# Last-step convolution order per image, chunk-level conv waits, and the rescheduled attention tail in a hand-synchronised conv plus attention kernel

A Trainium2 kernel in raw Bass, reviewed for correctness before it was run.

## The reference

~~~python
import numpy as np
import jax
import jax.numpy as jnp
def _softmax(x, axis=-1):
    return jax.nn.softmax(x, axis=axis)
def _gelu(x):
    return jax.nn.gelu(x, approximate=True)
def _silu(x):
    return jax.nn.silu(x)
def _sigmoid(x):
    return jax.nn.sigmoid(x)
def _layernorm(x, axis=-1, eps=1e-05):
    m = jnp.mean(x, axis=axis, keepdims=True)
    v = jnp.var(x, axis=axis, keepdims=True)
    return (x - m) / jnp.sqrt(v + eps)
def _scatter_add(tgt, idx, src, axis=0):
    return tgt.at[idx].add(src)
def _segment_sum(src, seg, n):
    return jax.ops.segment_sum(src, seg, n)
kernel_name = 'mk_conv_seq_d2_conv_nchw128_r2_b4e403'
def setup_inputs(seed: int=0):
    np.random.seed(seed)
    _w = jnp.asarray
    def _rec_inputs():
        import jax
        import jax.numpy as jnp
        _gk = jax.random.key(seed)
        x = -0.000125 + 0.9999 * jax.random.normal(jax.random.fold_in(_gk, 1), (16, 64, 64, 64), jnp.float32)
        return x
    x = _rec_inputs()
    def _L0_conv_setup():
        import jax, jax.numpy as jnp
        import numpy as np
        from jax import lax
        H_STEP = 1.0 / 3.0
        N_STEPS = 3
        def _conv(x, w):
            return lax.conv_general_dilated(x, w, window_strides=(1, 1), padding='SAME', dimension_numbers=('NCHW', 'OIHW', 'NCHW'))
        key = jax.random.key(seed)
        ks = jax.random.split(key, 5)
        B, C, H, W = (16, 64, 64, 64)
        fan_in = C * 9
        return {'x': jax.random.normal(ks[0], (B, C, H, W), dtype=jnp.float32), 'w1': jax.random.normal(ks[1], (C, C, 3, 3), dtype=jnp.float32) * (2.0 / fan_in) ** 0.5, 'b1': jax.random.normal(ks[2], (C,), dtype=jnp.float32) * 0.01, 'w2': jax.random.normal(ks[3], (C, C, 3, 3), dtype=jnp.float32) * (2.0 / fan_in) ** 0.5, 'b2': jax.random.normal(ks[4], (C,), dtype=jnp.float32) * 0.01}
    _L0_conv_all = _L0_conv_setup()
    _L0_conv_in = {k: v for k, v in _L0_conv_all.items() if k in ('w1', 'b1', 'w2', 'b2')}
    del _L0_conv_all
    def _L1_conv_setup():
        import jax, jax.numpy as jnp
        import numpy as np
        MIDC = 64
        HEADS = 8
        HEADC = MIDC // HEADS
        EPS = 1e-05
        def _ln(t, w, b):
            m = t.mean(-1, keepdims=True)
            s = jnp.std(t, axis=-1, ddof=1, keepdims=True)
            return w * ((t - m) / (s + EPS)) + b
        key = jax.random.key(seed)
        ks = jax.random.split(key, 8)
        B, C, H, W = (8, MIDC, 128, 128)
        s = 1.0 / np.sqrt(C)
        x = jax.random.normal(ks[0], (B, C, H, W), dtype=jnp.float32)
        qkv_w = jax.random.normal(ks[1], (3 * C, C), dtype=jnp.float32) * s
        o1_w = jax.random.normal(ks[2], (C, C), dtype=jnp.float32) * s
        o2_w = jax.random.normal(ks[3], (C, C), dtype=jnp.float32) * s
        kln_w = 1.0 + 0.1 * jax.random.normal(ks[4], (HEADS, 1, HEADC), dtype=jnp.float32)
        kln_b = 0.1 * jax.random.normal(ks[5], (HEADS, 1, HEADC), dtype=jnp.float32)
        vln_w = 1.0 + 0.1 * jax.random.normal(ks[6], (HEADS, 1, HEADC), dtype=jnp.float32)
        vln_b = 0.1 * jax.random.normal(ks[7], (HEADS, 1, HEADC), dtype=jnp.float32)
        return {'x': x, 'qkv_w': qkv_w, 'o1_w': o1_w, 'o2_w': o2_w, 'kln_w': kln_w, 'kln_b': kln_b, 'vln_w': vln_w, 'vln_b': vln_b}
    _L1_conv_all = _L1_conv_setup()
    _L1_conv_in = {k: v for k, v in _L1_conv_all.items() if k in ('qkv_w', 'o1_w', 'o2_w', 'kln_w', 'kln_b', 'vln_w', 'vln_b')}
    del _L1_conv_all
    return {'x': x, 'L0_conv_w1': _L0_conv_in['w1'], 'L0_conv_b1': _L0_conv_in['b1'], 'L0_conv_w2': _L0_conv_in['w2'], 'L0_conv_b2': _L0_conv_in['b2'], 'L1_conv_qkv_w': _L1_conv_in['qkv_w'], 'L1_conv_o1_w': _L1_conv_in['o1_w'], 'L1_conv_o2_w': _L1_conv_in['o2_w'], 'L1_conv_kln_w': _L1_conv_in['kln_w'], 'L1_conv_kln_b': _L1_conv_in['kln_b'], 'L1_conv_vln_w': _L1_conv_in['vln_w'], 'L1_conv_vln_b': _L1_conv_in['vln_b']}
def reference(x, L0_conv_w1, L0_conv_b1, L0_conv_w2, L0_conv_b2, L1_conv_qkv_w, L1_conv_o1_w, L1_conv_o2_w, L1_conv_kln_w, L1_conv_kln_b, L1_conv_vln_w, L1_conv_vln_b):
    import jax
    import jax.numpy as jnp
    def _L0_conv_ref(x, w1, b1, w2, b2):
        import jax, jax.numpy as jnp
        import numpy as np
        from jax import lax
        H_STEP = 1.0 / 3.0
        N_STEPS = 3
        def _conv(x, w):
            return lax.conv_general_dilated(x, w, window_strides=(1, 1), padding='SAME', dimension_numbers=('NCHW', 'OIHW', 'NCHW'))
        for _ in range(N_STEPS):
            t = jax.nn.relu(_conv(x, w1) + b1[None, :, None, None])
            x = x + H_STEP * (_conv(t, w2) + b2[None, :, None, None])
        return jax.nn.relu(x)
    def _L1_conv_ref(x, qkv_w, o1_w, o2_w, kln_w, kln_b, vln_w, vln_b):
        import jax, jax.numpy as jnp
        import numpy as np
        MIDC = 64
        HEADS = 8
        HEADC = MIDC // HEADS
        EPS = 1e-05
        def _ln(t, w, b):
            m = t.mean(-1, keepdims=True)
            s = jnp.std(t, axis=-1, ddof=1, keepdims=True)
            return w * ((t - m) / (s + EPS)) + b
        B, C, H, W = x.shape
        hc = C // HEADS
        N = H * W
        qkv = jnp.einsum('oc,bchw->bhwo', qkv_w, x)
        qkv = qkv.reshape(B, N, HEADS, 3 * hc).transpose(0, 2, 1, 3)
        q, k, v = jnp.split(qkv, 3, axis=-1)
        k = _ln(k, kln_w, kln_b)
        v = _ln(v, vln_w, vln_b)
        kv = jnp.einsum('bhnd,bhne->bhde', k, v) / N
        o = jnp.einsum('bhnd,bhde->bhne', q, kv)
        o = o.transpose(0, 2, 1, 3).reshape(B, H, W, C).transpose(0, 3, 1, 2)
        ret = o + x
        u = jnp.einsum('oc,bchw->bohw', o1_w, ret)
        u = jax.nn.gelu(u, approximate=False)
        u = jnp.einsum('oc,bchw->bohw', o2_w, u) + x
        return jax.nn.gelu(u, approximate=False)
    def _gn(v, G=32, eps=1e-05):
        B_, C_, H_, W_ = v.shape
        g = v.reshape(B_, G, C_ // G, H_, W_)
        m = jnp.mean(g, axis=(2, 3, 4), keepdims=True)
        s = jnp.var(g, axis=(2, 3, 4), keepdims=True)
        return ((g - m) / jnp.sqrt(s + eps)).reshape(v.shape)
    def _ln_c(v, eps=1e-06):
        m = jnp.mean(v, axis=1, keepdims=True)
        s = jnp.var(v, axis=1, keepdims=True)
        return (v - m) / jnp.sqrt(s + eps)
    def _ln_t(v, eps=1e-05):
        m = jnp.mean(v, axis=-1, keepdims=True)
        s = jnp.var(v, axis=-1, keepdims=True)
        return (v - m) / jnp.sqrt(s + eps)
    def _to_tokens(v):
        B_, C_, H_, W_ = v.shape
        return v.reshape(B_, C_, H_ * W_).transpose(0, 2, 1)
    def _from_tokens(t, like):
        B_, C_, H_, W_ = like.shape
        return t.transpose(0, 2, 1).reshape(B_, C_, H_, W_)
    x = _L0_conv_ref(x, L0_conv_w1, L0_conv_b1, L0_conv_w2, L0_conv_b2)
    x = _L1_conv_ref(x, L1_conv_qkv_w, L1_conv_o1_w, L1_conv_o2_w, L1_conv_kln_w, L1_conv_kln_b, L1_conv_vln_w, L1_conv_vln_b)
    return x
_drawn_inputs = setup_inputs
def setup_inputs(seed=0):
    import zlib
    import numpy as np
    out = dict(_drawn_inputs(seed))
    spreads = {}
    factors = {'L0_conv_b1': 8.0, 'L0_conv_b2': 8.0}
    for name, (base, spread) in spreads.items():
        noise = np.random.default_rng([zlib.crc32(name.encode()), seed]).standard_normal(out[name].shape)
        drawn = base * np.exp(spread * noise) if base else spread * noise
        out[name] = jnp.asarray(drawn.astype(out[name].dtype))
    for name, factor in factors.items():
        out[name] = (out[name] * factor).astype(out[name].dtype)
    return out
~~~

## The kernel before

This version passed the check below.

Parts that the change does not touch are left out, as marked.

~~~python
import concourse.bass as bass
from concourse import mybir
from contextlib import ExitStack
F32 = mybir.dt.float32
F32R = mybir.dt.float32r
ALU = mybir.AluOpType
ACT = mybir.ActivationFunctionType
AX = mybir.AxisListType
IMAGES, CH, ROWS, COLS = 16, 64, 64, 64
P = 2 * CH
PAIRS = IMAGES // 2
GROUPS = ROWS // 2
SKEWED = GROUPS + 1
PIX = GROUPS * COLS
STEPS = 3
H_STEP = 1.0 / 3.0
K = 3
PADDED = COLS + 2
BANK = 512
HEADS, HD = 8, 8
KV = 2 * CH
LN_EPS = 1e-5
ONE = CH + 1
BLOCKS = PIX // P
PER_BANK = BANK // (2 * KV)
PROJ = BLOCKS // PER_BANK
PX_BANK = 2 * PER_BANK
TAILS = PIX // BANK
SIZES = ((7, 7, 7, 6, 6), (8, 8, 8, 8))
SLOTS = [(k, k % 2, (k // 2) % 2, k // 4) for k in range(4 * STEPS)]
CHUNKS = [(slot, img, conv, step, sum(SIZES[conv][:n]), size)
          for slot, img, conv, step in SLOTS for n, size in enumerate(SIZES[conv])]
NC = len(CHUNKS)
SLOT_END = [sum(c[0] <= slot for c in CHUNKS) for slot in range(len(SLOTS))]
CONV_BANKS = 3
RING = 4
QUARTERS = 4
HALF = COLS // 2
def winograd(n):
    return CHUNKS[n][1] == 1 and CHUNKS[n][2] == 1
def made_by_dve(n):
    return CHUNKS[n % NC][1] == 1 or CHUNKS[n % NC][2] == 1
VALUES = sum(made_by_dve(n) for n in range(NC))
def value_number(n):
    return sum(made_by_dve(m) for m in range(n % NC + 1)) + n // NC * VALUES
def combined_number(n):
    return sum(c[0] == CHUNKS[n][0] for c in CHUNKS[:n]) % 2
UNITS = [1 + winograd(n) for n in range(NC)]
UNIT = [sum(UNITS[:n]) for n in range(NC)]
NU = sum(UNITS)
assert NU % CONV_BANKS == 0
DRAINS = 4
def last_use(n):
    mine = {(UNIT[n] + k) % DRAINS for k in range(UNITS[n])}
    before = [(m, UNIT[m % NC], UNITS[m % NC]) for m in range(n - NC, n)]
    return max(m for m, unit, units in before if mine & {(unit + k) % DRAINS for k in range(units)})
X_SPLIT = {42: (0, 0), 44: (0, 1), 46: (1, 0), 48: (1, 1)}
PROJECT, DEVIATION, INVERT, NORMALISE, OUTER, FOLD, UP, DOWN = (
    "project", "deviation", "invert", "normalise", "outer", "fold", "up", "down")
def steps(kind, img, *numbers):
    return [(kind, img, k) for k in numbers]
LATE = {n: [] for n in range(NC)}
for _kind, _img, _gaps in (
        (PROJECT, 0, (0, 0, 1, 1, 2, 2, 3, 3)), (DEVIATION, 0, (3, 5)), (INVERT, 0, (4, 6)),
        (NORMALISE, 0, (7, 9, 10, 10, 11, 11, 12, 12)), (OUTER, 0, (9, 10, 11, 11, 12, 12, 13, 13)),
        (FOLD, 0, (16, 18, 20, 22)),
        (PROJECT, 1, (14, 15, 18, 18, 19, 19, 20, 20)), (DEVIATION, 1, (20, 22)), (INVERT, 1, (21, 23)),
        (NORMALISE, 1, (22, 24, 26, 28, 28, 29, 29, 30)), (OUTER, 1, (24, 26, 28, 29, 29, 30, 30, 31)),
        (UP, 0, (25, 29, 31, 36)), (DOWN, 0, (27, 30, 36, 37)),
        (FOLD, 1, (32, 34, 36, 37)),
        (UP, 1, (39, 40, 41, 46)), (DOWN, 1, (40, 41, 46, 47))):
    for _k, _gap in enumerate(_gaps):
        LATE[_gap] += steps(_kind, _img, _k)
EARLY_LAST = {50: steps(PROJECT, 0, 0, 1, 2, 3),
              51: steps(PROJECT, 0, 4, 5, 6, 7) + steps(DEVIATION, 0, 0, 1),
              52: steps(INVERT, 0, 0) + steps(PROJECT, 1, 0, 1),
              53: steps(INVERT, 0, 1) + steps(NORMALISE, 0, 0, 1) + steps(PROJECT, 1, 2, 3)}
LAST = (steps(PROJECT, 1, 4, 5) + steps(NORMALISE, 0, 2, 3) + steps(OUTER, 0, 0, 1, 2, 3) + steps(DEVIATION, 1, 0)
        + steps(PROJECT, 1, 6, 7) + steps(NORMALISE, 0, 4, 5, 6, 7) + steps(OUTER, 0, 4, 5, 6, 7)
        + steps(DEVIATION, 1, 1) + steps(INVERT, 1, 0) + steps(FOLD, 0, 0) + steps(NORMALISE, 1, 0)
        + steps(FOLD, 0, 1) + steps(NORMALISE, 1, 1) + steps(FOLD, 0, 2) + steps(INVERT, 1, 1) + steps(FOLD, 0, 3)
        + steps(NORMALISE, 1, 2) + steps(UP, 0, 0) + steps(NORMALISE, 1, 3, 4) + steps(UP, 0, 1)
        + steps(NORMALISE, 1, 5) + steps(DOWN, 0, 0) + steps(NORMALISE, 1, 6) + steps(UP, 0, 2)
        + steps(NORMALISE, 1, 7) + steps(DOWN, 0, 1) + steps(OUTER, 1, *range(PROJ)) + steps(FOLD, 1, 0)
        + steps(UP, 0, 3) + steps(FOLD, 1, 1) + steps(DOWN, 0, 2) + steps(FOLD, 1, 2) + steps(DOWN, 0, 3)
        + steps(FOLD, 1, 3) + steps(UP, 1, 0, 1) + steps(DOWN, 1, 0) + steps(UP, 1, 2) + steps(DOWN, 1, 1)
        + steps(UP, 1, 3) + steps(DOWN, 1, 2, 3))
def ring_uses(todo):
    return [s for s in todo if s[0] in (PROJECT, UP, DOWN)]
RING_USES = ring_uses(sum(LATE.values(), []))
RING_LAST = ring_uses(sum(EARLY_LAST.values(), []) + LAST)
assert sorted(RING_USES) == sorted(RING_LAST)
assert len(RING_USES) % RING == 0
def i_is(i, value):
    return isinstance(i, int) and i == value
def conv_attention_kernel(nc, x, w1, b1, w2, b2, qkv_w, o1_w, o2_w, kln_w, kln_b, vln_w, vln_b, out):
    x_v = x.rearrange("(i k) c (j p) w -> i k p c j w", k=2, p=2)
    out_v = out.rearrange("(i k) c (j p) w -> i k p c j w", k=2, p=2)
    ctx = ExitStack()
    with ctx:
        def sb(name, shape, dt=F32):
            return ctx.enter_context(nc.sbuf_tensor(name, shape, dt))
        def sem(name):
            return ctx.enter_context(nc.semaphore(name))
        def pair_of(name, shape, dt=F32):
            return [sb(f"{name}{k}", shape, dt) for k in range(2)]
        x_in_both = sb("x_in", [P, BLOCKS * 2 * 2 * ONE])
        x_in = [x_in_both[:, PIX * k:PIX * (k + 1)].rearrange("p (j w) -> p j w", w=COLS) for k in range(2)]
        x_res = pair_of("x_res", [P, PIX])
        x_hi = pair_of("x_hi", [P, GROUPS, PADDED], F32R)
        x_lo = pair_of("x_lo", [P, GROUPS, PADDED], F32R)
        t_hi = sb("t_hi", [P, SKEWED, PADDED], F32R)
        t_lo = sb("t_lo", [P, SKEWED, PADDED], F32R)
# ... lines 114 to 162 left out
        banks = [ctx.enter_context(nc.psum_tensor(f"bank{k}", [P, BANK], F32)) for k in range(8)]
# ... lines 164 to 214 left out
        REST_DMAS = 3 + 3 + 4
        TAPS_AT, TRANSPOSE_AT, SPLIT_AT = {0: 1, 5: 2}, {1: 1, 6: 2}, {2: 1, 8: 2}
        @block.sync
        def _(sp):
            def load_half(i, k, half):
                groups = slice(16 * half, 16 * half + 16)
                for p in range(2):
                    sp.dma_start(x_in[k][CH * p:CH * p + CH, groups, :], x_v[i, k, p][:, groups, :]
                                 ).then_inc(x_loaded[k][half], 16)
            for half in range(2):
                load_half(0, 0, half)
            for p in range(2):
                sp.dma_start(b1_col[CH * p:CH * p + CH, :], b1.rearrange("(c a) -> c a", a=1)).then_inc(biases_in, 16)
                sp.dma_start(b2_col[CH * p:CH * p + CH, :], b2.rearrange("(c a) -> c a", a=1)).then_inc(biases_in, 16)
            for half in range(2):
                load_half(0, 1, half)
            sp.dma_start(w_raw[1], w2.rearrange("o c y x -> o (c y x)")).then_inc(w_in[1], 16)
            qkv_v = qkv_w.rearrange("(h t d) c -> t h d c", h=HEADS, t=3)
            for t, rows in enumerate((q_w[0:CH, :], kv_rows[0:CH, :], kv_rows[CH:P, :])):
                sp.dma_start(rows, qkv_v[t]).then_inc(rest_in, 16)
            sp.dma_start(o1_rows, o1_w).then_inc(rest_in, 16)
            for r in range(2):
                sp.dma_start(o_rows[:, r, :], o2_w).then_inc(rest_in, 16)
            for k, (w, b, mat) in enumerate(((kln_w, kln_b, k_affine), (vln_w, vln_b, v_affine))):
                sp.dma_start(ln_cols[:, k:k + 1], w.rearrange("h a d -> (h d) a")).then_inc(rest_in, 16)
                sp.dma_start(mat[CH:ONE, :], b.rearrange("h a d -> a (h d)")).then_inc(rest_in, 16)
            for k in range(2):
                sp.sem_inc(stored[k], 32)
            def load(i, k):
                sp.wait_ge(conv_out, i * NC + SLOT_END[2 + k])
                for half in range(2):
                    load_half(i + 1, k, half)
            def store(a, k, c):
                sp.wait_ge(y_ready, a * 2 * TAILS + k * TAILS + c + 1)
                for p in range(2):
                    sp.dma_start(out_v[a, k, p][:, c * 8:c * 8 + 8, :],
                                 y[c % 2][CH * p:CH * p + CH, :].rearrange("c (j w) -> c j w", w=COLS)
                                 ).then_inc(stored[c % 2], 16)
            def iteration(i, loads, stores):
                if loads:
                    load(i, 0)
                    load(i, 1)
                if stores:
                    for k in range(2):
                        for c in range(TAILS):
                            store(i - 1, k, c)
            iteration(0, True, False)
            with sp.Fori(1, PAIRS - 1) as i:
                iteration(i, True, True)
            iteration(PAIRS - 1, False, True)
            iteration(PAIRS, False, True)
            for k in range(2):
                sp.wait_ge(stored[k], 32 * (1 + IMAGES * TAILS // 2))
        @block.gpsimd
        def _(pool):
# ... lines 270 to 287 left out
        def _(act):
            act.dma_start(w_raw[0], w1.rearrange("o c y x -> o (c y x)")).then_inc(w_in[0], 16)
            def split_x_hi(i, k, half):
                groups = slice(16 * half, 16 * half + 16)
                act.wait_ge(x_loaded[k][half], 32 * (i + 1))
                nc.scalar.activation(x_hi[k][:, groups, 1:COLS + 1], x_in[k][:, groups, :], ACT.Copy
                                     ).then_inc(x_hi_split, 1)
            def split_w_hi(k):
                act.wait_ge(transposed, k + 1)
                for xx in range(K):
                    at = k * 2 * K + xx
                    nc.scalar.activation(w_hi[:, at:at + K + 1:K, :], w_ps(xx), ACT.Copy).then_inc(w_hi_written, 1)
            split_w_hi(0)
            for half in range(2):
# ... lines 302 to 309 left out
            def drain_conv(i, n):
                slot, img, conv, step, g0, size = CHUNKS[n]
                m = last_use(n)
                for part in range(UNITS[n]):
                    unit = UNIT[n] + part
                    act.wait_ge(conv_ready, i * NU + unit + 1)
                    if part == 0 and not (i_is(i, 0) and m < 0):
                        if made_by_dve(m):
                            act.wait_ge(value_made, i * VALUES + value_number(m))
                        else:
                            act.wait_ge(conv_out, i * NC + m + 1)
                    to = drain[unit % DRAINS][:, 0:size, 1:COLS + 1]
                    bank = conv_ps[unit % CONV_BANKS]
                    at = bank[:, 0:size * COLS].rearrange("p (j w) -> p j w", w=COLS)
                    if conv == 0:
                        if img == 0:
                            nc.scalar.activation(to, at, ACT.Relu, bias=b1_col[:, :])
                            to = t_hi[:, g0:g0 + size, 1:COLS + 1]
                        nc.scalar.activation(to, at, ACT.Relu, bias=b1_col[:, :]).then_inc(drained, 1)
                    elif img == 0:
                        nc.scalar.activation(to, at, ACT.Identity, bias=b2_third[:, :], scale=H_STEP
# ... lines 331 to 335 left out
            def write_hi(i, n):
# ... lines 337 to 349 left out
                else:
                    nc.scalar.activation(f_hi[img][:, pixels], x_res[img][:, pixels], ACT.Relu
                                         ).then_inc(hi_written, 1)
            def attention(a, todo, uses):
                for s in todo:
                    kind, img, k = s
                    rows = kv_last if img and uses is RING_LAST else kv
                    if kind == PROJECT:
# ... lines 358 to 364 left out
                        if img or k >= 2:
                            act.wait_ge(squares_summed, done - 1)
                        nc.scalar.activation(squares[k % 2][:, :], ps[:, :], ACT.Square).then_inc(proj_taken, 1)
                    elif kind == DEVIATION:
                        act.wait_ge(squares_summed, a * 2 * PROJ + img * PROJ + (k + 1) * PROJ // 2)
                        half = slice(k * PROJ // 2, (k + 1) * PROJ // 2)
                        nc.scalar.activation(rstd[img][:, half, :], rstd[img][:, half, :], ACT.Sqrt,
                                             scale=1.0 / (HD - 1)).then_inc(std_ready, 1)
                    elif kind == UP:
                        done = a * 2 * TAILS + img * TAILS + k
                        act.wait_ge(up_ready, done + 1)
                        if img or k >= 2:
                            act.wait_ge(g_split, done - 1)
                            act.wait_ge(down_ready, done - 1)
                        ps = ring_ps[uses.index(s) % RING]
                        nc.scalar.activation(g[k % 2][:, :], ps[:, :], ACT.Gelu)
                        nc.scalar.activation(g_hi[k % 2][:, :], ps[:, :], ACT.Gelu).then_inc(gelu_done, 1)
                    elif kind == DOWN:
                        act.wait_ge(down_added, a * 2 * TAILS + img * TAILS + k + 1)
                        nc.scalar.activation(y[k % 2][:, :], y[k % 2][:, :], ACT.Gelu).then_inc(y_ready, 1)
            def iteration(i, attends, splits, first=False):
                for n in range(NC):
                    drain_conv(i, n)
                    write_hi(i, n - 1)
                    if first:
                        set_up(n)
                    if attends:
                        attention(i - 1, LATE[n], RING_USES)
                    if not splits:
                        attention(i, EARLY_LAST.get(n, []), RING_LAST)
                    if splits and n in X_SPLIT:
                        split_x_hi(i + 1, *X_SPLIT[n])
            iteration(0, attends=False, splits=True, first=True)
            with act.Fori(1, PAIRS - 1) as i:
                iteration(i, attends=True, splits=True)
            iteration(PAIRS - 1, attends=True, splits=False)
            write_hi(PAIRS - 1, NC - 1)
            attention(PAIRS - 1, LAST, RING_LAST)
        @block.vector
        def _(dve):
            v = nc.vector
            steps = 0
            def link(instruction):
                nonlocal steps
                steps += 1
                instruction.then_inc(setup_step, 1)
                dve.wait_ge(setup_step, steps)
            def taps(k):
                v.memset(w_taps[k][:, :, 0, :], 0.0)
# ... lines 414 to 416 left out
                for r in range(K):
                    last = v.tensor_copy(w_taps[k][:, :, 1 + r, :], raw[:, r if k == 0 else K - 1 - r, :, :])
                return last
            def split_w_lo(k):
                for xx in range(K):
                    at = k * 2 * K + xx
                    dve.wait_ge(w_hi_written, k * K + xx + 1)
                    last = v.tensor_tensor(w_lo[:, at:at + K + 1:K, :], w_ps(xx),
                                           w_hi[:, at:at + K + 1:K, :].bitcast(F32), ALU.subtract)
                return last
            def transform_w():
# ... lines 428 to 432 left out
                for k, op in enumerate((ALU.add, ALU.subtract)):
# ... lines 434 to 436 left out
                    link(v.scalar_tensor_tensor(lo, full, 0.5, hi.bitcast(F32), ALU.mult, ALU.subtract))
            def split_x_lo(i, k, half):
                groups = slice(16 * half, 16 * half + 16)
                dve.wait_ge(x_hi_split, i * 4 + 2 * k + half + 1)
                v.tensor_tensor(x_lo[k][:, groups, 1:COLS + 1], x_in[k][:, groups, :],
                                x_hi[k][:, groups, 1:COLS + 1].bitcast(F32), ALU.subtract).then_inc(x_split, 1)
            def split_small(hi, lo, value):
                link(v.tensor_copy(hi, value))
                return v.tensor_tensor(lo, value, hi.bitcast(F32), ALU.subtract)
            def set_up(n):
# ... lines 447 to 453 left out
                if SPLIT_AT.get(n) == 1:
                    transform_w()
                    split_w_lo(1).then_inc(weights_split, 1)
                if TAPS_AT.get(n) == 2:
                    for w in (kvw_hi, kvw_lo, *gw_hi, *gw_lo, o2_hi, o2_lo):
# ... lines 459 to 468 left out
                if SPLIT_AT.get(n) == 2:
# ... lines 470 to 476 left out
                    for p in range(2):
# ... lines 478 to 480 left out
                        split_small(o2_hi[rows, CH * p:CH * p + CH], o2_lo[rows, CH * p:CH * p + CH],
                                    banks[7][rows, KV:KV + CH])
                    v.tensor_copy(o1_t[:, :], banks[7][0:CH, KV + CH:KV + 2 * CH]).then_inc(weights_split, 1)
            dve.wait_ge(ident_made, 1)
            taps(0).then_inc(taps_ready, 1)
            for k in range(2):
                for t in (x_hi, x_lo):
                    v.memset(t[k][:, :, 0:PADDED:PADDED - 1].bitcast(F32), 0.0)
            split_w_lo(0).then_inc(weights_split, 1)
            for half in range(2):
                split_x_lo(0, 0, half)
            dve.wait_ge(consts_made, DRAINS + 4)
            def take_conv(i, n):
# ... lines 494 to 497 left out
                if conv == 0:
# ... lines 499 to 513 left out
                    if img == 1:
# ... lines 515 to 518 left out
                        even, odd = (block[:, 0:size, 1 + k:COLS + 1:2] for k in range(2))
                        dve.wait_ge(conv_out, i * NC + n - 1)
                        v.tensor_tensor(four[:, 0:4:3], left, right, ALU.subtract)
                        v.tensor_tensor(four[:, 1], even, odd, ALU.add)
# ... lines 523 to 529 left out
                if img == 1:
# ... lines 531 to 534 left out
                    nth = sum(winograd(m) for m in range(n + 1))
                    dve.wait_ge(conv_out, i * NC + n - 1)
                    v.scalar_tensor_tensor(value[:, 0], m1, b2_third[:, :], m2, ALU.add, ALU.add)
                    v.scalar_tensor_tensor(value[:, 1], m1, b2_third[:, :], m2, ALU.add, ALU.subtract
                                           ).then_inc(pairs_combined, 1)
                    dve.wait_ge(pairs_combined, i * STEPS * TAILS + nth)
                    v.tensor_tensor(value[:, 0], value[:, 0], m0, ALU.add)
                    v.tensor_tensor(value[:, 1], value[:, 1], m3, ALU.subtract).then_inc(quarters_combined, 1)
                    dve.wait_ge(quarters_combined, i * STEPS * TAILS + nth)
                v.tensor_tensor(total, value, source, ALU.add).then_inc(value_made, 1)
            def write_lo(i, n):
                if i_is(i, 0) and n < 0:
# ... lines 547 to 561 left out
                else:
                    v.scalar_tensor_tensor(f_lo[img][:, pixels], x_res[img][:, pixels], 0.0,
                                           f_hi[img][:, pixels].bitcast(F32), ALU.max, ALU.subtract
                                           ).then_inc(conv_out, 1)
                    return
                v.tensor_tensor(lo, value, hi.bitcast(F32), ALU.subtract).then_inc(conv_out, 1)
            def attention(a, todo, uses):
                for s in todo:
# ... lines 570 to 573 left out
                    if kind == PROJECT:
                        dve.wait_ge(proj_taken, bank + 1)
                        v.tensor_reduce(rstd[img][:, k, :], squares[k % 2][:, :].rearrange("p (h d) -> p h d", d=HD),
                                        AX.X, ALU.add).then_inc(squares_summed, 1)
                    elif kind == INVERT:
                        half = rstd[img][:, k * PROJ // 2:(k + 1) * PROJ // 2, :]
                        dve.wait_ge(std_ready, a * 4 + img * 2 + k + 1)
                        v.tensor_scalar(half, half, LN_EPS, None, ALU.add).then_inc(std_eps, 1)
                        dve.wait_ge(std_eps, a * 4 + img * 2 + k + 1)
                        v.reciprocal(half, half).then_inc(rstd_ready, 1)
                    elif kind == NORMALISE:
                        dve.wait_ge(rstd_ready, a * 4 + img * 2 + k // (PROJ // 2) + 1)
                        rows = rows[:, 2 * PX_BANK * k:2 * PX_BANK * (k + 1), 0:CH].rearrange("p g (h d) -> p g h d", d=HD)
                        scale = rstd[img][:, k, :].rearrange("p (g h a) -> p g h a", h=HEADS, a=1)
                        v.tensor_tensor(rows, rows, scale.broadcast_to([P, 2 * PX_BANK, HEADS, HD]), ALU.mult
                                        ).then_inc(normalised, 1)
                    elif kind == OUTER and k == PROJ - 1:
                        dve.wait_ge(small_ready, a * 10 + img * 5 + 1)
                        v.tensor_copy(outer_sb[:, :], outer_ps).then_inc(small_taken, 1)
                    elif kind == FOLD:
                        dve.wait_ge(small_ready, a * 10 + img * 5 + k + 2)
                        if k == 0:
                            v.tensor_copy(half_affine, half_ps).then_inc(small_taken, 1)
                        elif k == 1:
                            v.tensor_tensor(kv_head[0:CH, :], head_ps, head_mask[:, :, :].rearrange("p h d -> p (h d)"),
                                            ALU.mult).then_inc(small_taken, 1)
                        elif k == 2:
                            v.tensor_tensor(mix[:, 0, :], mix_ps, ident2[:, 0, :], ALU.add)
                            v.tensor_tensor(mix[:, 1, :], mix_ps, ident2[:, 1, :], ALU.add).then_inc(small_taken, 1)
                        else:
                            for p in range(2):
                                rows = cols = slice(CH * p, CH * p + CH)
                                v.tensor_copy(gw_hi[img][rows, cols], gw_ps[rows, :]).then_inc(gw_hi_written, 1)
                                dve.wait_ge(gw_hi_written, a * 4 + img * 2 + p + 1)
                                low = v.tensor_tensor(gw_lo[img][rows, cols], gw_ps[rows, :],
                                                      gw_hi[img][rows, cols].bitcast(F32), ALU.subtract)
                            low.then_inc(small_taken, 1)
                    elif kind == UP:
                        dve.wait_ge(gelu_done, tail + 1)
                        v.tensor_tensor(g_lo[k % 2][:, :], g[k % 2][:, :], g_hi[k % 2][:, :].bitcast(F32),
                                        ALU.subtract).then_inc(g_split, 1)
                    elif kind == DOWN:
                        dve.wait_ge(down_ready, tail + 1)
                        dve.wait_ge(stored[k % 2], 32 * ((a * 2 + img) * TAILS // 2 + k // 2 + 1))
                        at = slice(BANK * k, BANK * (k + 1))
                        v.tensor_tensor(y[k % 2][:, :], ring_ps[uses.index(s) % RING][:, :],
                                        f_hi[img][:, at].bitcast(F32), ALU.add).then_inc(f_hi_added, 1)
                        dve.wait_ge(f_hi_added, tail + 1)
                        v.tensor_tensor(y[k % 2][:, :], y[k % 2][:, :], f_lo[img][:, at].bitcast(F32), ALU.add
                                        ).then_inc(down_added, 1)
            def iteration(i, attends, splits, first=False):
                for n in range(NC):
                    take_conv(i, n)
                    if made_by_dve(n - 1):
                        write_lo(i, n - 1)
                    if not made_by_dve(n):
                        write_lo(i, n)
                    if not splits and n == SLOT_END[3]:
                        v.memset(kv_last[:, :, CH:ONE], 1.0)
                    if first:
                        set_up(n)
                    if attends:
                        attention(i - 1, LATE[n], RING_USES)
                    if not splits:
                        attention(i, EARLY_LAST.get(n, []), RING_LAST)
                    if splits and n in X_SPLIT:
                        split_x_lo(i + 1, *X_SPLIT[n])
            iteration(0, attends=False, splits=True, first=True)
            with dve.Fori(1, PAIRS - 1) as i:
                iteration(i, attends=True, splits=True)
            iteration(PAIRS - 1, attends=True, splits=False)
            write_lo(PAIRS - 1, NC - 1)
            attention(PAIRS - 1, LAST, RING_LAST)
        @block.tensor
        def _(pe):
            mm = nc.tensor.matmul
            def transpose_taps(k):
                pe.wait_ge(taps_ready, k + 1)
                for xx in range(K):
                    for q in range(4):
                        last = nc.tensor.transpose(w_ps(xx)[:, q // 2, CH * (q % 2):CH * (q % 2 + 1)],
                                                   w_taps[k][:, xx, q:q + 2, :].rearrange("o s c -> o (s c)"),
                                                   ident[0:CH, 0:CH])
                last.then_inc(transposed, 1)
            def transpose_rest():
                pe.wait_ge(taps_ready, 3)
                nc.tensor.transpose(banks[7][:, 0:KV], kv_rows2.rearrange("o r c -> o (r c)"), ident[:, :])
                nc.tensor.transpose(banks[7][:, KV:KV + CH], o_rows.rearrange("o r c -> o (r c)"), ident[0:CH, 0:CH])
# ... lines 662 to 668 left out
            transpose_taps(0)
            pe.wait_ge(weights_split, 1)
            def three(ps, lhs, rhs, first, last):
                mm(ps, lhs[0], rhs[0], start=first, stop=False)
                mm(ps, lhs[0], rhs[1], start=False, stop=False)
                return mm(ps, lhs[1], rhs[0], start=False, stop=last)
            def products(n, part):
                g0, size = CHUNKS[n][4:]
                for k in range(2):
                    ps = conv_ps[(UNIT[n] + part) % CONV_BANKS][:, k * BANK // 2:(k + 1) * BANK // 2]
                    quarter = 2 * part + k
                    for stack in range(2):
                        at = (2 + 1 - stack) * K + (0 if quarter == 0 else K - 1)
                        lhs = ((w_hi[:, at, :], w_lo[:, at, :]) if quarter in (0, 3) else
                               (u_hi[:, quarter - 1, 1 - stack, :], u_lo[:, quarter - 1, 1 - stack, :]))
                        groups = slice(g0 + stack, g0 + stack + size)
                        last = three(ps, lhs, (v_hi[:, quarter, groups, :], v_lo[:, quarter, groups, :]),
                                     stack == 0, stack == 1)
                return last
            def convolve(i, n):
                slot, img, conv, step, g0, size = CHUNKS[n]
                if slot < 2:
                    pe.wait_ge(x_split, i * 4 + 2 * slot + 1 + (g0 + size >= GROUPS // 2))
                elif g0 == 0:
                    if i_is(i, 0) and slot == 2:
                        pe.wait_ge(weights_split, 2)
                    pe.wait_ge(conv_out, i * NC + SLOT_END[slot - 2])
                for part in range(UNITS[n]):
                    unit = UNIT[n] + part
                    if not (i_is(i, 0) and unit < CONV_BANKS):
                        pe.wait_ge(drained, i * NU + unit - CONV_BANKS + 1)
                    if UNITS[n] == 2:
                        products(n, part).then_inc(conv_ready, 1)
                if UNITS[n] == 2:
                    return
                hi, lo, pad = (x_hi[img], x_lo[img], 1) if conv == 0 else (t_hi, t_lo, 0)
                top, bottom = conv == 0 and g0 == 0, conv == 0 and g0 + size == SKEWED
                for nth, stack in enumerate((1, 0) if top else (0, 1)):
                    skip_first, skip_last = int(top and stack == 0), int(bottom and stack == 1)
                    ps = conv_ps[UNIT[n] % CONV_BANKS][:, skip_first * COLS:(size - skip_last) * COLS]
                    groups = slice(g0 + stack - pad + skip_first, g0 + stack - pad + size - skip_last)
                    for xx in range(K):
                        at = (conv * 2 + (stack if conv == 0 else 1 - stack)) * K + xx
                        cols = slice(xx, xx + COLS)
                        last = three(ps, (w_hi[:, at, :], w_lo[:, at, :]),
                                     (hi[:, groups, cols], lo[:, groups, cols]),
                                     nth == 0 and xx == 0, nth == 1 and xx == K - 1)
                last.then_inc(conv_ready, 1)
            def ring_free(a, s, uses):
                r = uses.index(s)
                if r >= RING or isinstance(a, int) and a > 0:
                    kind, img, k = uses[r - RING] if r >= RING else RING_USES[r - RING]
                    b = a if r >= RING else a - 1
                    if kind == PROJECT:
                        pe.wait_ge(proj_taken, b * 2 * PROJ + img * PROJ + k + 1)
                    elif kind == UP:
                        pe.wait_ge(gelu_done, b * 2 * TAILS + img * TAILS + k + 1)
                    else:
                        pe.wait_ge(down_added, b * 2 * TAILS + img * TAILS + k + 1)
                return ring_ps[r % RING]
            def attention(a, todo, uses):
                for s in todo:
                    kind, img, k = s
                    rows = kv_last if img and uses is RING_LAST else kv
                    tail = a * 2 * TAILS + img * TAILS + k
                    if kind == PROJECT:
                        chunk = SLOT_END[9 + img] + k // 2 if uses is RING_LAST else max(51, SLOT_END[9 + img] + k // 2)
                        pe.wait_ge(conv_out, a * NC + chunk + 1)
                        if i_is(a, 0) and k == 0:
                            pe.wait_ge(weights_split, 3)
                        ps = ring_free(a, s, uses)
                        for j in range(PER_BANK):
                            at = slice(P * (PER_BANK * k + j), P * (PER_BANK * k + j + 1))
                            to = ps[:, 2 * KV * j:2 * KV * (j + 1)]
                            mm(to, f_hi[img][:, at], kvw_hi[:, :], start=True, stop=False)
                            mm(to, f_hi[img][:, at], kvw_lo[:, :], start=False, stop=False)
                            last = mm(to, f_lo[img][:, at], kvw_hi[:, :], start=False, stop=True)
                        last.then_inc(proj_ready, 1)
                    elif kind == OUTER:
                        pe.wait_ge(normalised, a * 2 * PROJ + img * PROJ + k + 1)
                        if img and k == 0:
                            pe.wait_ge(small_taken, a * 10 + 5)
                        for j in range(PX_BANK):
                            at = 2 * (PX_BANK * k + j)
                            last = mm(outer_ps, rows[:, at, :], rows[:, at + 1, :], start=(k == 0 and j == 0),
                                      stop=(k == PROJ - 1 and j == PX_BANK - 1))
                        if k == PROJ - 1:
                            last.then_inc(small_ready, 1)
                    elif kind == FOLD:
                        pe.wait_ge(small_taken, a * 10 + img * 5 + k + 1)
                        if k == 0:
                            last = mm(half_ps, outer_sb[:, :], k_affine[:, :], start=True, stop=True)
                        elif k == 1:
                            last = mm(head_ps, half_affine, v_affine[:, :], start=True, stop=True)
                        elif k == 2:
                            last = mm(mix_ps, kv_head[:, :], q_w[:, :], start=True, stop=True)
                        else:
                            last = mm(gw_ps, ident[0:CH, :], o1_t[:, :],
                                      start=True, stop=True)
                        last.then_inc(small_ready, 1)
                    elif kind == UP:
                        if k == 0:
                            pe.wait_ge(small_taken, a * 10 + img * 5 + 5)
                        at = slice(BANK * k, BANK * (k + 1))
                        three(ring_free(a, s, uses)[:, :], (gw_hi[img][:, :], gw_lo[img][:, :]), (f_hi[img][:, at], f_lo[img][:, at]),
                              True, True).then_inc(up_ready, 1)
                    elif kind == DOWN:
                        pe.wait_ge(g_split, tail + 1)
                        three(ring_free(a, s, uses)[:, :], (o2_hi[:, :], o2_lo[:, :]), (g_hi[k % 2][:, :], g_lo[k % 2][:, :]),
                              True, True).then_inc(down_ready, 1)
            def iteration(i, attends, splits, first=False):
                for n in range(NC):
                    convolve(i, n)
# ... lines 782 to 792 left out
_INS = ["x", "L0_conv_w1", "L0_conv_b1", "L0_conv_w2", "L0_conv_b2", "L1_conv_qkv_w", "L1_conv_o1_w", "L1_conv_o2_w",
        "L1_conv_kln_w", "L1_conv_kln_b", "L1_conv_vln_w", "L1_conv_vln_b"]
def kernel(**inputs):
# ... lines 796 to 800 left out
    for name in _INS:
        a = np.ascontiguousarray(inputs[name])
        arrays[f"in_{name}"] = a
        args.append(nc.dram_tensor(f"in_{name}", a.shape, mybir.dt.from_np(a.dtype), kind="ExternalInput").ap())
    args.append(nc.dram_tensor("out", (IMAGES, CH, ROWS, COLS), F32, kind="ExternalOutput").ap())
# ... lines 806 to 809 left out
~~~

## The change

In the last integration step, image 0 now runs both of its convolutions before image 1 starts. Its final activations are therefore ready earlier, and the last pair's attention can begin under image 1's convolutions. PE waits for the one producer chunk each convolution chunk needs, through `needed(n)`, instead of for a whole slot. Image 1's input split moves to the start of its own iteration, because its `x_hi`/`x_lo` are now read until late in the previous one. The final DOWN stage adds the residual from `x_res` in a single vector instruction.

~~~diff
--- before.py
+++ after.py
@@ -26,13 +26,22 @@
 PROJ = BLOCKS // PER_BANK
 PX_BANK = 2 * PER_BANK
 TAILS = PIX // BANK
 SIZES = ((7, 7, 7, 6, 6), (8, 8, 8, 8))
-SLOTS = [(k, k % 2, (k // 2) % 2, k // 4) for k in range(4 * STEPS)]
+SLOTS = [(k, k % 2, k // 2 % 2, k // 4) if k < 4 * STEPS - 4 else (k, k // 2 % 2, k % 2, k // 4)
+         for k in range(4 * STEPS)]
 CHUNKS = [(slot, img, conv, step, sum(SIZES[conv][:n]), size)
           for slot, img, conv, step in SLOTS for n, size in enumerate(SIZES[conv])]
 NC = len(CHUNKS)
-SLOT_END = [sum(c[0] <= slot for c in CHUNKS) for slot in range(len(SLOTS))]
+def first_chunk(img, conv, step):
+    return next(n for n, c in enumerate(CHUNKS) if c[1:4] == (img, conv, step))
+FIRST_STEP_END = [first_chunk(img, 1, 0) + len(SIZES[1]) for img in range(2)]
+LAST_CONV = [first_chunk(img, 1, STEPS - 1) for img in range(2)]
+def needed(n):
+    slot, img, conv, step, g0, size = CHUNKS[n]
+    group = g0 + size if conv == 1 else min(g0 + size, GROUPS) - 1
+    return next(m for m, c in enumerate(CHUNKS) if (c[1], c[2], c[3]) == (img, 1 - conv, step - 1 + conv)
+                and c[4] <= group < c[4] + c[5])
 CONV_BANKS = 3
 RING = 4
 QUARTERS = 4
 HALF = COLS // 2
@@ -43,9 +52,9 @@
 VALUES = sum(made_by_dve(n) for n in range(NC))
 def value_number(n):
     return sum(made_by_dve(m) for m in range(n % NC + 1)) + n // NC * VALUES
 def combined_number(n):
-    return sum(c[0] == CHUNKS[n][0] for c in CHUNKS[:n]) % 2
+    return sum(c[1] == 1 for c in CHUNKS[:n % NC]) % 2
 UNITS = [1 + winograd(n) for n in range(NC)]
 UNIT = [sum(UNITS[:n]) for n in range(NC)]
 NU = sum(UNITS)
 assert NU % CONV_BANKS == 0
@@ -53,9 +62,9 @@
 def last_use(n):
     mine = {(UNIT[n] + k) % DRAINS for k in range(UNITS[n])}
     before = [(m, UNIT[m % NC], UNITS[m % NC]) for m in range(n - NC, n)]
     return max(m for m, unit, units in before if mine & {(unit + k) % DRAINS for k in range(units)})
-X_SPLIT = {42: (0, 0), 44: (0, 1), 46: (1, 0), 48: (1, 1)}
+X_SPLIT = ({42: 0, 44: 1}, {0: 0, 2: 1})
 PROJECT, DEVIATION, INVERT, NORMALISE, OUTER, FOLD, UP, DOWN = (
     "project", "deviation", "invert", "normalise", "outer", "fold", "up", "down")
 def steps(kind, img, *numbers):
     return [(kind, img, k) for k in numbers]
@@ -67,25 +76,31 @@
         (PROJECT, 1, (14, 15, 18, 18, 19, 19, 20, 20)), (DEVIATION, 1, (20, 22)), (INVERT, 1, (21, 23)),
         (NORMALISE, 1, (22, 24, 26, 28, 28, 29, 29, 30)), (OUTER, 1, (24, 26, 28, 29, 29, 30, 30, 31)),
         (UP, 0, (25, 29, 31, 36)), (DOWN, 0, (27, 30, 36, 37)),
         (FOLD, 1, (32, 34, 36, 37)),
-        (UP, 1, (39, 40, 41, 46)), (DOWN, 1, (40, 41, 46, 47))):
+        (UP, 1, (39, 40, 41, 42)), (DOWN, 1, (40, 41, 42, 43))):
     for _k, _gap in enumerate(_gaps):
         LATE[_gap] += steps(_kind, _img, _k)
-EARLY_LAST = {50: steps(PROJECT, 0, 0, 1, 2, 3),
-              51: steps(PROJECT, 0, 4, 5, 6, 7) + steps(DEVIATION, 0, 0, 1),
-              52: steps(INVERT, 0, 0) + steps(PROJECT, 1, 0, 1),
-              53: steps(INVERT, 0, 1) + steps(NORMALISE, 0, 0, 1) + steps(PROJECT, 1, 2, 3)}
-LAST = (steps(PROJECT, 1, 4, 5) + steps(NORMALISE, 0, 2, 3) + steps(OUTER, 0, 0, 1, 2, 3) + steps(DEVIATION, 1, 0)
-        + steps(PROJECT, 1, 6, 7) + steps(NORMALISE, 0, 4, 5, 6, 7) + steps(OUTER, 0, 4, 5, 6, 7)
-        + steps(DEVIATION, 1, 1) + steps(INVERT, 1, 0) + steps(FOLD, 0, 0) + steps(NORMALISE, 1, 0)
-        + steps(FOLD, 0, 1) + steps(NORMALISE, 1, 1) + steps(FOLD, 0, 2) + steps(INVERT, 1, 1) + steps(FOLD, 0, 3)
-        + steps(NORMALISE, 1, 2) + steps(UP, 0, 0) + steps(NORMALISE, 1, 3, 4) + steps(UP, 0, 1)
-        + steps(NORMALISE, 1, 5) + steps(DOWN, 0, 0) + steps(NORMALISE, 1, 6) + steps(UP, 0, 2)
-        + steps(NORMALISE, 1, 7) + steps(DOWN, 0, 1) + steps(OUTER, 1, *range(PROJ)) + steps(FOLD, 1, 0)
-        + steps(UP, 0, 3) + steps(FOLD, 1, 1) + steps(DOWN, 0, 2) + steps(FOLD, 1, 2) + steps(DOWN, 0, 3)
-        + steps(FOLD, 1, 3) + steps(UP, 1, 0, 1) + steps(DOWN, 1, 0) + steps(UP, 1, 2) + steps(DOWN, 1, 1)
-        + steps(UP, 1, 3) + steps(DOWN, 1, 2, 3))
+EARLY_LAST = {n: [] for n in range(NC)}
+for _kind, _gaps in (
+        (PROJECT, (44, 44, 45, 45, 46, 46, 47, 47)), (DEVIATION, (46, 48)), (INVERT, (47, 49)),
+        (NORMALISE, (48, 49, 50, 51, 52, 53)), (OUTER, (50, 51, 52, 53))):
+    for _k, _gap in enumerate(_gaps):
+        EARLY_LAST[_gap] += steps(_kind, 0, _k)
+EARLY_LAST[52] += steps(PROJECT, 1, 0, 1)
+EARLY_LAST[53] += steps(PROJECT, 1, 2, 3)
+LAST = (steps(PROJECT, 1, 4, 5) + steps(DEVIATION, 1, 0) + steps(PROJECT, 1, 6, 7)
+        + steps(NORMALISE, 0, 6) + steps(INVERT, 1, 0) + steps(DEVIATION, 1, 1) + steps(NORMALISE, 0, 7)
+        + steps(OUTER, 0, 4, 5, 6, 7) + steps(INVERT, 1, 1) + steps(FOLD, 0, 0) + steps(NORMALISE, 1, 0)
+        + steps(FOLD, 0, 1) + steps(NORMALISE, 1, 1) + steps(FOLD, 0, 2) + steps(NORMALISE, 1, 2)
+        + steps(FOLD, 0, 3) + steps(NORMALISE, 1, 3) + steps(UP, 0, 0) + steps(OUTER, 1, 0, 1, 2, 3)
+        + steps(NORMALISE, 1, 4) + steps(UP, 0, 1) + steps(NORMALISE, 1, 5) + steps(DOWN, 0, 0)
+        + steps(NORMALISE, 1, 6) + steps(UP, 0, 2) + steps(NORMALISE, 1, 7) + steps(DOWN, 0, 1)
+        + steps(OUTER, 1, 4, 5, 6, 7) + steps(FOLD, 1, 0) + steps(UP, 0, 3) + steps(FOLD, 1, 1)
+        + steps(DOWN, 0, 2) + steps(FOLD, 1, 2) + steps(FOLD, 1, 3) + steps(DOWN, 0, 3)
+        + steps(UP, 1, 0, 1) + steps(DOWN, 1, 0) + steps(UP, 1, 2) + steps(DOWN, 1, 1) + steps(UP, 1, 3)
+        + steps(DOWN, 1, 2, 3))
+LATE_END = 1 + max(n for n in range(NC) if LATE[n])
 def ring_uses(todo):
     return [s for s in todo if s[0] in (PROJECT, UP, DOWN)]
 RING_USES = ring_uses(sum(LATE.values(), []))
 RING_LAST = ring_uses(sum(EARLY_LAST.values(), []) + LAST)
@@ -240,9 +255,9 @@
                 sp.dma_start(mat[CH:ONE, :], b.rearrange("h a d -> a (h d)")).then_inc(rest_in, 16)
             for k in range(2):
                 sp.sem_inc(stored[k], 32)
             def load(i, k):
-                sp.wait_ge(conv_out, i * NC + SLOT_END[2 + k])
+                sp.wait_ge(conv_out, i * NC + FIRST_STEP_END[k])
                 for half in range(2):
                     load_half(i + 1, k, half)
             def store(a, k, c):
                 sp.wait_ge(y_ready, a * 2 * TAILS + k * TAILS + c + 1)
@@ -391,10 +406,12 @@
                     if attends:
                         attention(i - 1, LATE[n], RING_USES)
                     if not splits:
                         attention(i, EARLY_LAST.get(n, []), RING_LAST)
-                    if splits and n in X_SPLIT:
-                        split_x_hi(i + 1, *X_SPLIT[n])
+                    if splits and n in X_SPLIT[0]:
+                        split_x_hi(i + 1, 0, X_SPLIT[0][n])
+                    if not first and n in X_SPLIT[1]:
+                        split_x_hi(i, 1, X_SPLIT[1][n])
             iteration(0, attends=False, splits=True, first=True)
             with act.Fori(1, PAIRS - 1) as i:
                 iteration(i, attends=True, splits=True)
             iteration(PAIRS - 1, attends=True, splits=False)
@@ -615,10 +632,15 @@
                     elif kind == DOWN:
                         dve.wait_ge(down_ready, tail + 1)
                         dve.wait_ge(stored[k % 2], 32 * ((a * 2 + img) * TAILS // 2 + k // 2 + 1))
                         at = slice(BANK * k, BANK * (k + 1))
-                        v.tensor_tensor(y[k % 2][:, :], ring_ps[uses.index(s) % RING][:, :],
-                                        f_hi[img][:, at].bitcast(F32), ALU.add).then_inc(f_hi_added, 1)
+                        ps = ring_ps[uses.index(s) % RING]
+                        if uses is RING_LAST:
+                            v.scalar_tensor_tensor(y[k % 2][:, :], x_res[img][:, at], 0.0, ps[:, :], ALU.max, ALU.add
+                                                   ).then_inc(down_added, 1)
+                            continue
+                        v.tensor_tensor(y[k % 2][:, :], ps[:, :], f_hi[img][:, at].bitcast(F32), ALU.add
+                                        ).then_inc(f_hi_added, 1)
                         dve.wait_ge(f_hi_added, tail + 1)
                         v.tensor_tensor(y[k % 2][:, :], y[k % 2][:, :], f_lo[img][:, at].bitcast(F32), ALU.add
                                         ).then_inc(down_added, 1)
             def iteration(i, attends, splits, first=False):
@@ -627,18 +649,20 @@
                     if made_by_dve(n - 1):
                         write_lo(i, n - 1)
                     if not made_by_dve(n):
                         write_lo(i, n)
-                    if not splits and n == SLOT_END[3]:
+                    if not splits and n == FIRST_STEP_END[1]:
                         v.memset(kv_last[:, :, CH:ONE], 1.0)
                     if first:
                         set_up(n)
                     if attends:
                         attention(i - 1, LATE[n], RING_USES)
                     if not splits:
                         attention(i, EARLY_LAST.get(n, []), RING_LAST)
-                    if splits and n in X_SPLIT:
-                        split_x_lo(i + 1, *X_SPLIT[n])
+                    if splits and n in X_SPLIT[0]:
+                        split_x_lo(i + 1, 0, X_SPLIT[0][n])
+                    if not first and n in X_SPLIT[1]:
+                        split_x_lo(i, 1, X_SPLIT[1][n])
             iteration(0, attends=False, splits=True, first=True)
             with dve.Fori(1, PAIRS - 1) as i:
                 iteration(i, attends=True, splits=True)
             iteration(PAIRS - 1, attends=True, splits=False)
@@ -686,14 +710,14 @@
                                      stack == 0, stack == 1)
                 return last
             def convolve(i, n):
                 slot, img, conv, step, g0, size = CHUNKS[n]
-                if slot < 2:
-                    pe.wait_ge(x_split, i * 4 + 2 * slot + 1 + (g0 + size >= GROUPS // 2))
-                elif g0 == 0:
-                    if i_is(i, 0) and slot == 2:
+                if conv == 0 and step == 0:
+                    pe.wait_ge(x_split, i * 4 + 2 * img + 1 + (g0 + size >= GROUPS // 2))
+                else:
+                    if i_is(i, 0) and n == first_chunk(0, 1, 0):
                         pe.wait_ge(weights_split, 2)
-                    pe.wait_ge(conv_out, i * NC + SLOT_END[slot - 2])
+                    pe.wait_ge(conv_out, i * NC + needed(n) + 1)
                 for part in range(UNITS[n]):
                     unit = UNIT[n] + part
                     if not (i_is(i, 0) and unit < CONV_BANKS):
                         pe.wait_ge(drained, i * NU + unit - CONV_BANKS + 1)
@@ -731,12 +755,10 @@
                     kind, img, k = s
                     rows = kv_last if img and uses is RING_LAST else kv
                     tail = a * 2 * TAILS + img * TAILS + k
                     if kind == PROJECT:
-                        chunk = SLOT_END[9 + img] + k // 2 if uses is RING_LAST else max(51, SLOT_END[9 + img] + k // 2)
-                        pe.wait_ge(conv_out, a * NC + chunk + 1)
-                        if i_is(a, 0) and k == 0:
-                            pe.wait_ge(weights_split, 3)
+                        chunk = LAST_CONV[img] + k // 2
+                        pe.wait_ge(conv_out, a * NC + (chunk if uses is RING_LAST else max(LATE_END, chunk)) + 1)
                         ps = ring_free(a, s, uses)
                         for j in range(PER_BANK):
                             at = slice(P * (PER_BANK * k + j), P * (PER_BANK * k + j + 1))
                             to = ps[:, 2 * KV * j:2 * KV * (j + 1)]
~~~

## The check

The check is the build for the chip, then a run in the instruction-level simulator with its race detector on. The run must end, and the outputs must be finite and agree with the reference within bounds. The ways it can end:

A. it passes
B. a data race: two accesses to the same memory (SBUF, PSUM or DRAM) that nothing orders, a PSUM bank conflict among them
C. a semaphore race: a wait that different increments can meet, or an increment or clear that is not ordered with a wait and can change what the wait sees
D. deadlock or hang: instructions wait on each other for ever, whether the build finds the cycle, the simulator stops, or the run times out
E. NaN or inf turns up in an output or on the way
F. wrong values: finite, but they differ from the reference by more than the check allows
G. a read of memory that was never written or still holds another tile's data, or an access out of bounds
H. the build refuses the kernel: no space, an operand or instruction that the hardware rules do not allow, or a check of the builder such as low-precision accumulation
I. the chip stops the program with an error

## The review, before the run

**Chunk order.** Steps 0 and 1 are unchanged. Step 2 becomes 36–40 (image 0 conv 0), 41–44 (image 0 conv 1), 45–49 (image 1 conv 0) and 50–53 (image 1 conv 1). `NC`=54 and `NU`=66 stay, and 66 % 3 = 0.

**`needed(n)`.**
- Conv 1 reads t groups g0..g0+size. Chunks 41–44 need groups 8, 16, 24, 32, which are chunks 37, 38, 39, 40. Chunks 50–53 need 46–49.
- Conv 0 reads up to g0+size-1, capped at 31. Chunks 36–40 need 28, 29, 30, 31, 31, and 45–49 need 32, 33, 34, 35, 35.
- Producers still writing touch only higher groups, so nothing overlaps.
- DVE publishes chunk m at step m or m+1, and the nearest dependency is four chunks back. PE cannot block itself.

**Overwriting t, v and x.** ACT writes chunk n's result only after `act.wait_ge(conv_ready, i * NU + unit + 1)`. PE finishes in order, so earlier chunks have finished reading by then.

**Image 1 split at n=0 and n=2.** PE last read `x_hi[1]` at 45–49 of the previous iteration. `drain_conv(i, 0)` has already waited for a later `conv_ready`. DVE's `x_lo[1]` write waits on `x_hi_split`. Counts per pair run i*4+3 and +4 at n=0 and 2, then (i+1)*4+1 and +2 at 42 and 44, which matches `i * 4 + 2 * img + 1 + …`. `FIRST_STEP_END` is [14, 18], the old values, so reloads of `x_in` and the `kv_last` memset still follow the last `x_in` reads. The last iteration still splits its own image 1, because the condition is `not first`.

**Combined buffers.** Chunks 49 and 50 are now adjacent uses by image 1. The old parity would give both 0. The new count gives 22 and 23, so parities 0 and 1. Chunk 50's previous user is 48, and chunk 51's is 49. The wait `dve.wait_ge(conv_out, i * NC + n - 1)` covers chunk n-2, and DVE has already published that one.

**Drain buffers.** `last_use` is recomputed from the new order. Chunk 50 depends on 47, 51 on 49, and 52 on 50. All are earlier in DVE order.

**f_hi and f_lo.** Image 0's are now rewritten from chunk 41. The previous pair's last readers are UP 0 at gap 36 and DOWN 0 at gap 37. ACT waits for `up_ready` and `down_added` there before `write_hi(41)`. Image 1's readers end at gap 43, and the rewrite starts at chunk 50.

**Ring banks: the place that deserves the least trust.** Inside the loop `a` is symbolic, so `ring_free` emits no wait for r < 4. The only guard is PROJECT's `max(LATE_END, chunk)`. The last four LATE ring uses are DOWN 1, UP 3, DOWN 2 and DOWN 3 of image 1, ending at gap 43. `LATE_END` is 44. `conv_out` of chunk 44 comes at DVE step 45, after DVE's DOWN at gap 43, and DVE waited on `gelu_done` for UP 3 at gap 42. This closes. The removed `weights_split, 3` wait sat behind `i_is(a, 0)`, which a symbolic `a` never meets. The increment at n=8 also precedes `conv_out` 45 on the same engine.

**EARLY_LAST and LAST.**
- Each of the 32 ring uses occurs once, and every engine walks the same list.
- NORMALISE, DEVIATION, INVERT and DOWN appear in count order for each image.
- OUTER 1 0–3 opens its group after `small_taken` a*10+5, and no FOLD falls before OUTER 1 7. Nothing can clear its bits or still be reading its bank.
- PROJECT 0 at gaps 44–47 waits for chunks 41–44, with three steps of slack. PROJECT 1 at gaps 52 and 53 waits for 50 and 51.
- `kv` was last read by OUTER 1 at gap 31.

**Final DOWN.** `max(x_res, 0) + ps` equals the split residual to rounding. There is one PSUM input, `down_added` is still incremented once, and the skipped `f_hi_added` has no later waiter. `x_res` is not rewritten after the last pair.

**Residual risk.** Omitted lines could still use `SLOT_END` or test `slot`. The visible code tests `conv`, `img` and `step`.

A 87, B 4, C 1, D 3, E 0.5, F 2.5, G 0.5, H 1.5, I 0

Forecast: A

## The result

The version passed the check.

## Which parts matter

Each of these was run through the same check:

- the change without its part at lines 395 to 620 (from `if splits and n in X_SPLIT:`) of the kernel before: deadlocked ("DeadlockException: Deadlock detected! / simulate(): machine quiescent with 48 timeline(s) still parked — deadlock: /   core 0 I-2206: parked on SemWait { wait: SyncWait { sync_type: semaphore, id: 124, ant_name: Some("x_hi_split"), wait_mode: sem_ge_imm, wait_value: Some(5), wait_reg: None }, receive_overhead_ns: 7 }")

## Why

The version passed the check. Apart from one part, the reasons below come from reading the code, not from a run.

**Image 1's input split.** In the new order chunks 45–49 (image 1, conv 0, step 2) still read `x_hi[1]` and `x_lo[1]`. The old gaps 46 and 48 could have overwritten them during those reads (not run). The split now runs at n=0 and n=2 of image 1's own iteration. By then `drain_conv(i, 0)` has passed `act.wait_ge(conv_ready, i * NU + unit + 1)`, and PE is past chunk 49. DVE's write follows through `dve.wait_ge(x_hi_split, i * 4 + 2 * k + half + 1)`. Increments still come in the order 4i+3 and 4i+4, then 4(i+1)+1 and 4(i+1)+2.

The run with a part left out decides that ACT and DVE must change together.
- DVE, in iteration 0 at n=42, calls `split_x_lo(1, 0, 0)` after `take_conv` and `write_lo`. It waits for 1·4+0+0+1 = 5, the value in the message.
- ACT, at the same n, comes after `drain_conv` and `write_hi` to the old `if splits and n in X_SPLIT:`. `X_SPLIT` is now a tuple of two dicts, so an integer is never in it. ACT emits no further `split_x_hi`, and the fifth increment does not exist.

So DVE waits for an increment that ACT's program lacks, rather than in a cycle. That run also restored the old DOWN code, but it stopped long before reaching it, so it says nothing about DOWN.

**Chunk waits.** `pe.wait_ge(conv_out, i * NC + needed(n) + 1)` names the highest group read, and the counter covers every lower chunk. The tightest distance is four: chunk 41 needs 37 and chunk 53 needs 49. DVE publishes chunk m at step m or m+1, so PE does not wait on its own later work.

**Combined buffers.** Chunks 49 and 50, both of image 1, are now adjacent in the order. The old per-slot count gives both parity 0. The new count gives 22 and 23. The wait `conv_out, i * NC + n - 1` covers only chunk n-2, so under the old formula that wait would not have made 50's writes wait for 49's reads (not run; some lines that use the buffer are left out).

**Ring banks.** For symbolic `a`, `ring_free` emits no wait when r < 4. The last four LATE uses are DOWN 1, UP 3, DOWN 2 and DOWN 3 of image 1, done by gap 43. PROJECT waits for `conv_out` through at least chunk `LATE_END` = 44, published at DVE step 45. PE had also passed chunk 53's wait for chunk 49 in the iteration before.

Moving UP and DOWN from gaps 46 and 47 to 42 and 43 matters in the last iteration. There `a` is an integer, and the second PROJECT at gap 44 waits on `gelu_done` for the previous pair's UP 3. With UP 3 at gap 46, PE would have waited for a matmul later in its own program (not run).

**Dropped wait.** `weights_split, 3` stood behind `i_is(a, 0)`. Pair 0's projections run inside `Fori`, where `a` is not an int, so the wait was never emitted there. The setup at n=8 precedes chunk 44's `conv_out` on DVE.

**Final DOWN.** It increments `down_added` once. The skipped `f_hi_added` has no waiter after the last LATE DOWN.

The evidence does not settle how much numerical margin remains, or what the reordering and the new waits gain in time.

## On a chip

No chip run is shown. The kernel leans on Sqrt and Gelu activations, and the Trainium skill's page "ScalarE: Activation LUTs" says these are table approximations with per-function error budgets, loose for sqrt. The pass therefore leaves open the exact error on a chip, as well as the timing of the new schedule.

## The review in hindsight

The forecast was right. The step that decided most was the image 1 split: the review placed the last reads at chunks 45–49, found the order in `drain_conv(i, 0)`, and counted `x_hi_split` and `x_split` through a whole pair. The run with a part left out agrees with that count at one point, since it parked at exactly the value 5 that the formula gives for the next pair's first half. Comparing the old and new `combined_number` at chunks 49 and 50 was also needed, because the reordering made them neighbours.

One statement was too strong. For the ring banks the review wrote "The only guard is PROJECT's `max(LATE_END, chunk)`." PE runs in order, and in the previous iteration it has already passed `needed(53)` = 49, a wait for `conv_out` 50 of that pair. DVE's work of gap 43 lies before that, so the place named as least trusted was ordered twice. The review also did not say why the LATE gaps 46 and 47 had to move earlier. In the last iteration the integer branch of `ring_free` would otherwise make PE wait for its own later matmul.

## What to carry to other kernels

When a change reorders work in a hand-synchronised kernel, list again who still reads each buffer at the points where another engine refills it, and recount parities for pairs that have become neighbours. When a schedule table changes shape, check every engine's use of it: a membership test left in the old form can be false without any error, and one engine then waits for an increment that no other engine emits, as the run with a part left out did. When two schedules share a ring, check that every use a wait refers to comes earlier in the waiting engine's own program.
